# A change to a kernel

A Trainium2 kernel in raw Bass. Each change is traced through the code before it is run; then its result is given, and at the end why.

## The inputs

The reference program's inputs, by name, type and shape:

~~~text
x: float32 [2, 2048, 512]
ctx_1024: float32 [2, 77, 512]
L0_attn_W_in: float32 [1552, 512]
L0_attn_conv_w: float32 [1536, 4]
L0_attn_conv_b: float32 [1536]
L0_attn_A_param: float32 [16]
L0_attn_dt_bias: float32 [16]
L0_attn_W_out: float32 [512, 512]
L0_xattn_q_w: float32 [512, 512]
L0_xattn_q_b: float32 [512]
L0_xattn_k_w: float32 [512, 512]
L0_xattn_k_b: float32 [512]
L0_xattn_v_w: float32 [512, 512]
L0_xattn_v_b: float32 [512]
L0_xattn_o_w: float32 [512, 512]
L0_xattn_o_b: float32 [512]
L0_ffn_slot_query: float32 [1, 16, 512]
L0_ffn_d_Wq: float32 [512, 512]
L0_ffn_d_Wk: float32 [512, 512]
L0_ffn_d_Wv: float32 [512, 512]
L0_ffn_d_Wo: float32 [512, 512]
L0_ffn_d_bq: float32 [512]
L0_ffn_d_bk: float32 [512]
L0_ffn_d_bv: float32 [512]
L0_ffn_d_bo: float32 [512]
L0_ffn_c_Wq: float32 [512, 512]
L0_ffn_c_Wk: float32 [512, 512]
L0_ffn_c_Wv: float32 [512, 512]
L0_ffn_c_Wo: float32 [512, 512]
L0_ffn_c_bq: float32 [512]
L0_ffn_c_bk: float32 [512]
L0_ffn_c_bv: float32 [512]
L0_ffn_c_bo: float32 [512]
L0_ffn_e_ln_g: float32 [16, 512]
L0_ffn_e_ln_b: float32 [16, 512]
L0_ffn_e_W1: float32 [16, 512, 2048]
L0_ffn_e_b1: float32 [16, 2048]
L0_ffn_e_Wg: float32 [16, 512, 2048]
L0_ffn_e_bg: float32 [16, 2048]
L0_ffn_e_W2: float32 [16, 2048, 512]
L0_ffn_e_b2: float32 [16, 512]
~~~

## The kernel

This version passes the check below. Parts that the changes do not touch are left out, as marked.

~~~python
from contextlib import ExitStack
import concourse.bass as bass
import concourse.mybir as mybir
F32 = mybir.dt.float32
ALU = mybir.AluOpType
ACT = mybir.ActivationFunctionType
AX = mybir.AxisListType
P = 128
BATCH, SEQ, D = 2, 2048, 512
TOKENS = BATCH * SEQ
TILES = TOKENS // P
CHUNKS = SEQ // P
KC = D // P
HEADS = 16
HD = D // HEADS
HG = P // HD
GROUPS = HEADS // HG
# ... lines 18 to 22 left out
SLOTS = 16
SROWS = HEADS * SLOTS
SM = SROWS // P
# ... lines 26 to 28 left out
SCALE = float(HD) ** -0.5
NEG = -3.0e38
UNIT = 4096
UNITS = 6
FQ = F // 4
def broadcast(ap, shape):
    return ap.broadcast_to(shape)
BT = 2 * P
BLOCKS = SEQ // BT
# ... lines 38 to 44 stand in the diff
CONV0_AT = XT_AT - CT * BT
PROJ0_AT = CONV0_AT - CT * PROJ_W
CONV1_AT = PROJ0_AT - CT * BT
PROJ1_AT = CONV1_AT - CT * PROJ_W
class Stage:
    def __init__(self, nc, tag, arena=None, room=0, lends=False):
        self.nc, self.tag, self.stack, self.arena, self.room, self.used, self.taken, self.lends = nc, tag, ExitStack(), arena, room, 0, [], lends
    def __enter__(self):
        return self
    def __exit__(self, *a):
# ... lines 55 to 57 left out
        return self.stack.__exit__(*a)
    def sb(self, name, shape):
        size = 1
        for n in shape[1:]:
            size *= n
        if self.arena is not None and self.used + size <= self.room:
            flat = self.arena[0:shape[0], self.used:self.used + size]
            self.used += size
            return shaped(flat, shape)
        return self.stack.enter_context(self.nc.sbuf_tensor(f"{self.tag}_{name}", shape, F32))
    def banks(self, n=8):
        return [self.stack.enter_context(self.nc.psum_tensor(f"{self.tag}_bank{i}", [P, 512], F32)) for i in range(n)]
# ... lines 70 to 76 left out
ROWS = BATCH * SLOTS
# ... lines 78 to 85 left out
    def sb(self, shape):
        size = 1
        for n in shape[1:]:
            size *= n
        flat = self.space[0:shape[0], self.at:self.at + size]
        self.at += size
        assert self.at <= self.end
        return shaped(flat, shape)
def shaped(flat, shape):
    names = "abcd"[:len(shape) - 1]
    dims = dict(zip(names, shape[1:]))
    return flat.rearrange(f"p ({' '.join(names)}) -> p {' '.join(names)}", **dims)
def wait_later(eng, sem, value):
    if not isinstance(value, int) or value > 0:
        eng.wait_ge(sem, value)
# ... lines 101 to 110 stand in the diff
        pe.wait_ge(hold["xT_in"][b % 2], 16 * (b // 2 + 1))
    wait_later(pe, s["proj_out"], q - 1)
    for i, m in enumerate(PAIRS[q % NP]):
        for k in range(KC):
            last = nc.tensor.matmul(bank[:, i * BT:(i + 1) * BT], hold["win"][:, k, m * P:(m + 1) * P],
                                    hold["xT"][b % 2][:, k, :], start=(k == 0), stop=(k == KC - 1))
    last.then_inc(s["proj_done"], 1)
def take_pair(nc, act, hold, q, bank):
    s, b, taps, convb = hold["mix"], q // NP, hold["taps"], hold["convb"]
    m0 = PAIRS[q % NP][0]
    proj, conv = hold["proj"][b % 2], hold["conv"][b % 2]
    act.wait_ge(s["proj_done"], q + 1)
    if q >= 2 * NP:
        act.wait_ge(s["convCB"], cb_pairs(q - 2 * NP))
        act.wait_ge(s["y_done"], 2 * (b - 2) + 2)
    if b:
        act.wait_ge(s["proj_out"], q - NP + 1)
        nc.scalar.activation(proj[:, m0:m0 + 2, 0:HALO], hold["proj"][(b - 1) % 2][:, m0:m0 + 2, BT:BT + HALO], ACT.Copy).then_inc(s["halo_done"], 1)
    nc.scalar.activation(proj[:, m0:m0 + 2, HALO:], bank[:].rearrange("p (m t) -> p m t", m=2), ACT.Copy).then_inc(s["halo_done"], 1)
    for i in range(2):
        last = nc.scalar.activation(conv[:, m0 + i, :], bank[:, i * BT:(i + 1) * BT], ACT.Identity, bias=convb[:, m0 + i:m0 + i + 1], scale=taps[:, m0 + i, HALO:TAPS])
    last.then_inc(s["proj_out"], 1)
def halo_steps(q):
    return q + 1 + max(0, q + 1 - NP)
def weigh_taps(nc, act, hold, q):
    s, b, taps = hold["mix"], q // NP, hold["taps"]
    m0, n = PAIRS[q % NP][0], x_pairs(q)
    proj, product = hold["proj"][b % 2], hold["product"][(n - 1) % 2]
    act.wait_ge(s["halo_done"], halo_steps(q))
    wait_later(act, s["convX"], n - 2)
    if b == 0:
        act.wait_ge(s["halo_zeros"], 1)
    for k in range(HALO):
        for i in range(2):
            last = nc.scalar.activation(product[:, k, i, :], proj[:, m0 + i, k:k + BT], ACT.Copy, scale=taps[:, m0 + i, k:k + 1])
    last.then_inc(s["prod_done"], 1)
def add_taps(nc, pool, hold, q):
    s, b = hold["mix"], q // NP
    m0, n = PAIRS[q % NP][0], x_pairs(q)
    conv, product = hold["conv"][b % 2][:, m0:m0 + 2, :], hold["product"][(n - 1) % 2]
    pool.wait_ge(s["proj_out"], q + 1)
    pool.wait_ge(s["prod_done"], n)
    for k in range(HALO):
        if k:
            pool.wait_ge(s["convX_step"], 2 * (n - 1) + k)
        last = nc.gpsimd.tensor_tensor(conv, conv, product[:, k, :, :], ALU.add)
        last.then_inc(s["convX_step"] if k < HALO - 1 else s["convX"], 1)
def convolve(nc, dve, hold, q):
    s, b, taps = hold["mix"], q // NP, hold["taps"]
    m0, n = PAIRS[q % NP][0], cb_pairs(q)
    proj, conv = hold["proj"][b % 2], hold["conv"][b % 2]
    dve.wait_ge(s["proj_out"], q + 1)
    dve.wait_ge(s["halo_done"], halo_steps(q))
    if b == 0:
        dve.wait_ge(s["halo_zeros"], 1)
    for k in range(HALO):
        if k:
            dve.wait_ge(s["conv_step"], 2 * (n - 1) + k)
        for i in range(2):
            last = nc.vector.scalar_tensor_tensor(conv[:, m0 + i, :], proj[:, m0 + i, k:k + BT], taps[:, m0 + i, k:k + 1],
                                                  conv[:, m0 + i, :], ALU.mult, ALU.add)
        last.then_inc(s["conv_step"] if k < HALO - 1 else s["convCB"], 1)
def tables_stage(nc, io, hold):
    with Stage(nc, "tab", hold["arena"], PROJ0_AT, lends=True) as st:
        wdt = st.sb("wdt", [P, KC, HD])
# ... lines 176 to 179 left out
        zrelu = st.sb("zrelu", [P, BATCH, 512])
        zexp = zln = zabs
        arow = zrelu
# ... lines 183 to 197 left out
        wq, wkT = hold["q_w"], hold["o_w"]
        spare = Place(hold["space"], hold["rows_at"], hold["rows_at"] + 2048)
        ctxT = spare.sb([P, KC, BATCH * CTX])
        kb = st.sb("kb", [P, GROUPS])
        qb = st.sb("qb", [P, GROUPS])
# ... lines 203 to 209 stand in the diff
        M1, KBIAS = (bank[0], bank[1], bank[3], bank[4]), bank[5]
# ... lines 211 to 217 stand in the diff
        def small_loads(act):
            act.wait_ge(s["zeros"], 3)
            for q in range(QB):
                act.dma_start(bias[HD * q:HD * q + HEADS, :], io["dt_bias"].rearrange("(h o) -> h o", o=1)).then_inc(s["small"], 16)
                act.dma_start(apar[HD * q:HD * q + HEADS, :], io["A_param"].rearrange("(h o) -> h o", o=1)).then_inc(s["small"], 16)
        SMALL_AP = 2 * QB * 16
        with nc.Block() as block:
            @block.sync
            def _(sp):
# ... lines 227 to 243 left out
                sp.wait_ge(s["zeros"], 1)
# ... lines 245 to 248 left out
                sp.dma_start(hold["convb"][:], io["conv_b"]).then_inc(s["taps_in"], 16)
                weights_in(wv, io["v_w"], s["vw_in"])
                token_rows(2)
                sp.dma_start(vb[:], broadcast(io["v_b"].rearrange("(o n) -> o n", o=1), [CTX, D])).then_inc(s["vb_in"], 16)
                for i in range(3, 2 * KC):
# ... lines 254 to 260 stand in the diff
                weights_in(wkT, io["d_WkT"], s["kT_in"])
                mixer_tokens(1)
                weights_in(hold["wout"], io["WoutT"], hold["mixer_in"])
                sp.wait_ge(s["rates_out"], 1)
                for b in range(BATCH):
                    for i in range(2):
# ... lines 267 to 270 left out
            def _(pool):
                nc.gpsimd.memset(wdt[:], 0.0).then_inc(s["zeros"], 1)
                nc.gpsimd.memset(bias[:], 0.0).then_inc(s["zeros"], 1)
                nc.gpsimd.memset(apar[:], 0.0).then_inc(s["zeros"], 1)
                nc.gpsimd.memset(hold["ident"][:], 0.0).then_inc(s["zeros"], 1)
                nc.gpsimd.memset(tri[:], 1.0).then_inc(s["zeros"], 1)
                nc.gpsimd.memset(ones[:], 1.0).then_inc(s["zeros"], 1)
                nc.gpsimd.memset(hold["mask"][:], 0.0).then_inc(s["zeros"], 1)
                pool.wait_ge(s["zeros"], 7)
                nc.gpsimd.affine_select(out=hold["ident"][:], in_=hold["ident"][:], compare_op=ALU.not_equal, fill=1.0, base=0,
                                        pattern=[[-1, P]], channel_multiplier=1).then_inc(s["consts"], 1)
                nc.gpsimd.affine_select(out=tri[:], in_=tri[:], compare_op=ALU.is_ge, fill=0.0, base=0,
                                        pattern=[[1, P]], channel_multiplier=-1).then_inc(s["consts"], 1)
# ... lines 284 to 294 stand in the diff
                    b, k = i // KC, i % KC
                    pe.wait_ge(blk_in[i % 3], 16 * (i // 3 + 1))
                    for q in range(QB):
                        last = nc.tensor.matmul(bank[b][HD * q:HD * (q + 1), :], wdt[:, k, :], xblk[i % 3][:, q * 512:(q + 1) * 512],
                                                start=(k == 0), stop=(k == KC - 1))
                    last.then_inc(s["blk_used"], 1)
                def keep_busy(n):
                    for i in range(n):
                        nc.tensor.matmul(bank[6][:, 0:P], hold["ident"][:], hold["ident"][:], start=True, stop=True)
# ... lines 304 to 317 left out
                def turn_steps(b):
                    pe.wait_ge(s["kbd_done"], 1)
                    pe.wait_ge(s["consts"], 2)
                    pe.wait_ge(s["a_ready"], 2 - b)
                    for sub in range(4):
                        last = nc.tensor.transpose(bank[2 + b][:, sub * P:(sub + 1) * P], arow[:, b, sub * P:(sub + 1) * P], hold["ident"][:])
                    last.then_inc(s["a_turned"], 1)
                def project(q):
                    pe.wait_ge(win_in[q // 2], 16)
                    project_pair(nc, pe, hold, q, PROJ[q % 2])
                pe.wait_ge(s["consts"], 1)
                keep_busy(6)
                keys()
                project(0)
# ... lines 332 to 339 left out
                project(1)
# ... lines 341 to 343 left out
                project(2)
# ... lines 345 to 348 left out
                nc.tensor.matmul(bank[1][:], ones[:], atok[:], start=True, stop=True).then_inc(s["sums1"], 1)
                project(3)
                pe.wait_ge(s["exp_ready"], 1)
                pe.wait_ge(s["cum_ready"], 1)
                nc.tensor.matmul(bank[0][:], tri[:], neg[:], start=True, stop=True)
                nc.tensor.matmul(bank[1][:], ones[:], neg[:], start=True, stop=True).then_inc(s["sums2"], 1)
# ... lines 355 to 366 stand in the diff
                    for i in range(2):
                        last = nc.tensor.transpose(RATES[:, (2 * b + i) * P:(2 * b + i + 1) * P], rate[:, b, i * 8:(i + 1) * 8, :], hold["ident"][:])
                last.then_inc(s["rates_turned"], 1)
                pe.wait_ge(s["kT_in"], 16)
                pe.wait_ge(s["sq_ready"], 1)
                pe.wait_ge(s["norm_steps"], 1)
                for k in range(KC):
                    for g in range(GROUPS):
                        last = nc.tensor.matmul(M1[k][:, g * HG * SLOTS:(g + 1) * HG * SLOTS], wkT[:, g, k * P:(k + 1) * P],
                                                sqbd[:, g, :, :], start=True, stop=True)
                    last.then_inc(s["m1_ready"], 1)
                pe.wait_ge(s["rates_out"], 1)
                for g in range(GROUPS):
                    half = (g % 2) * HG * SLOTS
# ... lines 381 to 393 stand in the diff
                for b in range(BATCH):
                    act.wait_ge(s["blk_used"], KC * (b + 1))
                    nc.scalar.activation(zabs[:, b, :], bank[b][:], ACT.Abs, bias=bias[:]).then_inc(s["softplus"], 1)
                    act.wait_ge(s["softplus"], 2 * b + 1)
                    nc.scalar.activation(zexp[:, b, :], zabs[:, b, :], ACT.Exp, scale=-1.0).then_inc(s["softplus"], 1)
                    if b == 0:
                        take(1)
                for b in (1, 0):
                    act.wait_ge(s["softplus"], 2 * b + 2)
                    nc.scalar.activation(zln[:, b, :], zexp[:, b, :], ACT.Ln, bias=1.0).then_inc(s["logs"], 1)
                take(2)
                act.wait_ge(s["cum_ready"], 1)
                nc.scalar.activation(neg[:], cum[:], ACT.Exp, scale=-1.0).then_inc(s["exp_ready"], 1)
# ... lines 407 to 414 stand in the diff
                    act.wait_ge(s["m1_ready"], k + 1)
                    nc.scalar.activation(hold["m1"][:, k, :], M1[k][:, 0:SROWS], ACT.Copy).then_inc(s["m1_done"], 1)
            def running_sums(dve, sums, carry, out, first, before):
                def flat(x):
                    return x[:].rearrange("p b h c -> p (b h c)")
# ... lines 420 to 423 left out
                nc.vector.memset(carry[:, :, :, 0], 0.0).then_inc(s["carry_steps"], 1)
                dve.wait_ge(s["carry_steps"], first + 2)
                return nc.vector.tensor_tensor(flat(out), sums, flat(carry), ALU.add)
            @block.vector
            def _(dve):
# ... lines 429 to 434 stand in the diff
                for i in range(GROUPS // 2):
                    gs = slice(2 * i, 2 * i + 2)
                    last = nc.vector.tensor_tensor(hold["k"][:, :, gs, :].rearrange("p b g s -> p g b s"),
                                                   bank[2 + i][:].rearrange("p (g r) -> p g r", g=2)[:, :, 0:BATCH * CTX].rearrange("p g (b s) -> p g b s", b=BATCH),
                                                   broadcast(kb[:, gs].unsqueeze(2).unsqueeze(3), [P, 2, BATCH, CTX]), ALU.add)
                last.then_inc(s["kbd_done"], 1)
# ... lines 441 to 444 left out
                for b in range(BATCH):
                    dve.wait_ge(s["softplus"], 2 * b + 1)
                    nc.vector.tensor_scalar(zrelu[:, b, :], bank[b][:], bias[:], 0.0, ALU.add, ALU.max).then_inc(s["dt_steps"], 1)
                    dve.wait_ge(s["dt_steps"], 2 * b + 1)
                    nc.vector.tensor_scalar(zrelu[:, b, :], zrelu[:, b, :], apar[:], None, ALU.mult).then_inc(s["dt_steps"], 1)
                dve.wait_ge(s["dt_steps"], 2 * BATCH)
                for i, b in enumerate((1, 0)):
                    dve.wait_ge(s["logs"], i + 1)
                    nc.vector.scalar_tensor_tensor(arow[:, b, :], zln[:, b, :], apar[:], zrelu[:, b, :], ALU.mult, ALU.add).then_inc(s["a_ready"], 1)
# ... lines 454 to 459 left out
                convolve(nc, dve, hold, NX)
# ... lines 461 to 471 left out
                nc.vector.tensor_tensor(rate[:, 1, :, :].rearrange("p c (h g) -> p c g h", g=GROUPS), by_head(pos[:, 0, :, :]),
                                        by_head(rnorm[:]), ALU.mult).then_inc(s["tables_done"], 1)
                dve.wait_ge(s["q_ready"], 1)
                for h in range(HG):
                    r = slice(h * HD, (h + 1) * HD)
# ... lines 477 to 484 stand in the diff
MAGIC = 0x5F3759DF
def norm_stats(nc, sem, x, stats):
    for i in range(len(x)):
        last = nc.vector.bn_stats(stats[:, i, 0:6], x[i])
    last.then_inc(sem, 1)
# ... lines 490 to 495 left out
        last = nc.vector.bn_aggr(stats[:, i, 6:8], stats[:, i, 0:6])
# ... lines 497 to 509 left out
        last = nc.vector.scalar_tensor_tensor(y, t, 1.5, y, ALU.add, ALU.mult)
# ... lines 511 to 538 left out
        last = nc.vector.tensor_scalar(out[i], x[i], stats[:, i, 6:7], stats[:, i, 9:10], ALU.subtract, ALU.mult)
    return last
def mixer_parts(nc, io, hold, st):
# ... lines 542 to 544 left out
    scores = st.sb("scores", [P, HG, GROUPS, P])
# ... lines 546 to 552 left out
    bank, SC = hold["banks"], hold["score_banks"]
    PROJ, BTURN, XTURN, SCORE = bank[0:2], bank[2], bank[3], [SC[:, i, :] for i in range(4)]
# ... lines 555 to 559 left out
    rate_v = io["rates"].rearrange("(c h n) t -> c h n t", c=CHUNKS, h=HG)
    LAST = CHUNKS - 1
    LAST_PAIR = BLOCKS * NP - 1
    def load_turned(sp, b):
        sp.wait_ge(s["proj_done"], NP * (b - 1))
        sp.dma_start(hold["xT"][b % 2][:], io["xT"][:, b * BT:(b + 1) * BT].rearrange("(k p) n -> p k n", p=P)).then_inc(xT_in[b % 2], 16)
    def load_rates(sp, c):
        wait_later(sp, s["yT_done"], 2 * (c - 1))
        for h in range(HG):
            sp.dma_start(rateT[c % 2][h * HD:(h + 1) * HD, :, :], broadcast(rate_v[c, h].unsqueeze(0), [HD, BATCH * GROUPS, P])).then_inc(rate_in[c % 2], 16)
# ... lines 570 to 574 left out
        sp.dma_start(x1_v[c * P:(c + 1) * P, :, :], x1[c % 2][:]).then_inc(x1_stored[c % 2], 16)
    def outputs(c):
        return OUT if c < LAST else LAST_OUT
    def project(pe, q):
        if q <= LAST_PAIR:
            project_pair(nc, pe, hold, q, PROJ[q % 2])
# ... lines 581 to 593 stand in the diff
        last.then_inc(s["x_turned"], 1)
    def score(pe, c):
        at, conv = (c % 2) * P, hold["conv"][c // 2 % 2]
        wait_later(pe, s["res_done"], 2 * c)
        for g in range(GROUPS):
            for h in range(HG):
                r = slice(h * HD, (h + 1) * HD)
# ... lines 601 to 608 left out
    def weigh_steps(pe, c):
# ... lines 610 to 614 left out
        pe.wait_ge(s["scores_masked"], HG * c + HG)
        for g in range(GROUPS):
            for h in range(HG):
                hh = g * HG + h
                last = nc.tensor.matmul(Y[h * HD:(h + 1) * HD, g * P:(g + 1) * P], xs[:, hh * HD:(hh + 1) * HD], scores[:, h, g, :],
# ... lines 620 to 627 left out
    def take_b(act, c):
        act.wait_ge(s["b_turned"], c + 1)
        wait_later(act, s["state_done"], c)
        nc.scalar.activation(btok[:], BTURN[:], ACT.Copy).then_inc(s["btok_done"], 1)
    def take(act, q):
        if q <= LAST_PAIR:
            take_pair(nc, act, hold, q, PROJ[q % 2])
            if q % NP < NX:
                weigh_taps(nc, act, hold, q)
# ... lines 637 to 643 left out
    def weigh_x(dve, c):
        dve.wait_ge(s["x_turned"], c + 1)
        wait_later(dve, s["y_done"], c)
        nc.vector.tensor_tensor(xs[:].rearrange("p (h d) -> p h d", h=HEADS), XTURN[:].rearrange("p (h d) -> p h d", h=HEADS),
                                broadcast(hold["decay"][:, c, :].unsqueeze(2), [P, HEADS, HD]), ALU.mult).then_inc(s["xs_done"], 1)
    def mask_scores(dve, c):
        dve.wait_ge(s["scores_done"], c + 1)
        for h in range(HG):
            nc.vector.tensor_tensor(scores[:, h, :, :], SCORE[h].rearrange("p (g l) -> p g l", g=GROUPS),
                                    broadcast(hold["tri"][:].unsqueeze(1), [P, GROUPS, P]), ALU.mult).then_inc(s["scores_masked"], 1)
    def advance_state(dve, c):
        dve.wait_ge(s["y_done"], c + 1)
        dve.wait_ge(s["state_done"], c + 1)
        for h in range(HG):
            r = slice(h * HD, (h + 1) * HD)
            last = nc.vector.tensor_tensor(state[r, :, r], STATE[r, :].rearrange("p (g q) -> p g q", g=GROUPS)[:, :, r], state[r, :, r], ALU.add)
        last.then_inc(s["state_added"], 1)
    def rate_outputs(dve, c):
        dve.wait_ge(s["y_done"], c + 1)
        dve.wait_ge(rate_in[c % 2], 16 * HG * (c // 2 + 1))
# ... lines 664 to 680 left out
    return dict(load_turned=load_turned, load_rates=load_rates, load_residual=load_residual, store=store, project=project, turn=turn, score=score,
                add_to_state=add_to_state, weigh_steps=weigh_steps, project_out=project_out, take_b=take_b, take=take, normalise=normalise,
                weigh_x=weigh_x, mask_scores=mask_scores, advance_state=advance_state, rate_outputs=rate_outputs, residual=residual, norm=norm,
                state=state, x1_stored=x1_stored, last_pair=LAST_PAIR)
def ring_turn(n):
    return n - sum(at < n for at in EXTRA_AT)
# ... lines 687 to 703 left out
        sp.dma_start(dst.rearrange("p (q n) -> p q n", q=2), src.rearrange("o p q n -> (o p) q n")).then_inc(arrived, 16)
MIXER_OVER = 7
LATE_ROWS = {1: CHUNKS - 2, 2: CHUNKS - 1}
LATE_STORES = {2: CHUNKS - 2, 3: CHUNKS - 1}
SLOT_WEIGHTS = {4: ("dwv", "d_Wv"), 5: ("dwo", "d_Wo")}
# ... lines 709 to 716 stand in the diff
            combine = combine_parts(nc, io, hold, ct)
            cross_rows(nc, io, hold, ring, ring_in, st, first, slots, combine)
def cross_rows(nc, io, hold, ring, ring_in, st, first, slots, combine):
    wq, wo, qbias = hold["q_w"], hold["o_w"], hold["qbias"]
    space = hold["space"]
    b = Place(space, B_AT + UNIT // 2, C_AT)
# ... lines 723 to 744 left out
    SC, (TO, AV, TOK, SLOT) = hold["score_banks"], hold["banks"]
    mix = hold["mix"]
    scores = SC[:, :, 0:HG * CTX].rearrange("p i (h s) -> p i h s", s=CTX)
    probs = pr[:].rearrange("p (i h) s -> p i h s", i=HG)
    s = st.sems("ob_in", "zeros", "mix_turned", "x1T_done", "q_done", "qT_done", "sc_done", "masked", "top_done", "shifted", "exp_done",
# ... lines 750 to 764 left out
    def turn_x1(pe, t, u, half):
# ... lines 766 to 770 left out
        for k in range(KC):
            last = nc.tensor.transpose(TOK[:, k * P:(k + 1) * P], x1[u][:, k * P:(k + 1) * P], hold["ident"][:])
        last.then_inc(s["mix_turned"], 1)
    def queries(pe, t):
# ... lines 775 to 777 left out
        for g in range(GROUPS):
            for k in range(KC):
                last = nc.tensor.matmul(AV[:, g * P:(g + 1) * P], wq[:, k, g * P:(g + 1) * P], x1T[:, k, :],
                                        start=(k == 0), stop=(k == KC - 1))
        last.then_inc(s["q_done"], 1)
    def score(pe, t, b):
        pe.wait_ge(s["qT_done"], t + 1)
        if isinstance(t, int) and t == 0:
            pe.wait_ge(mix["scores_masked"], HG * CHUNKS)
        wait_later(pe, s["prT_done"], HG * t)
        for g in range(GROUPS):
            for h in range(HG):
                r = slice(h * HD, (h + 1) * HD)
                last = nc.tensor.matmul(SC[:, h, g * CTX:(g + 1) * CTX], qT[r, g, :], hold["k"][r, b, g, :], start=True, stop=True)
        last.then_inc(s["sc_done"], 1)
    def turn_probs(pe, t):
        pe.wait_ge(s["normed"], t + 1)
        for g in range(GROUPS):
            for h in range(HG):
                last = nc.tensor.transpose(SC[0:CTX, g, h * P:(h + 1) * P], pr[:, h * GROUPS + g, :], hold["ident"][:])
            last.then_inc(s["pr_turned"], 1)
    def weigh_values(pe, t, b):
        pe.wait_ge(s["qT_done"], min(t + 2, TILES) if isinstance(t, int) else t + 2)
        for g in range(GROUPS):
            pe.wait_ge(s["prT_done"], GROUPS * t + g + 1)
            for i in range(HG):
                h, r = g * HG + i, i * HD
                last = nc.tensor.matmul(AV[r:r + HD, g * P:(g + 1) * P], hold["v"][:, b, h * HD:(h + 1) * HD], prT[:, h, :],
# ... lines 806 to 823 left out
    def turn_x2(pe, t, u):
# ... lines 825 to 828 left out
        for k in range(KC):
            last = nc.tensor.transpose(out[:, k * P:(k + 1) * P], x2[u][:, k * P:(k + 1) * P], hold["ident"][:])
# ... lines 831 to 839 left out
    def turn_slots(pe, t):
        pe.wait_ge(s["slot_exp"], t + 1)
        wait_later(pe, s["sp_prT_done"], t)
        for m in range(SM):
            last = nc.tensor.transpose(slot_bank(t)[:, SROWS + m * P:SROWS + (m + 1) * P], sp_pr[:, m, :], hold["ident"][:])
# ... lines 845 to 847 left out
        for m, to in enumerate((TOK, TO)):
# ... lines 849 to 855 left out
    def take_x1T(act, t):
        act.wait_ge(s["mix_turned"], t + 1)
        wait_later(act, s["q_done"], t)
        nc.scalar.activation(x1T[:].rearrange("p k t -> p (k t)"), TOK[:], ACT.Copy).then_inc(s["x1T_done"], 1)
# ... lines 860 to 862 left out
    def take_x2T(act, t, u, half):
# ... lines 864 to 866 left out
        nc.scalar.activation(x2T[u][:].rearrange("p k t -> p (k t)"), turned_bank(t), ACT.Copy).then_inc(s["x2T_done"], 1)
# ... lines 868 to 878 left out
    def take_probsT(act, t):
        wait_later(act, s["av_done"], t)
        for g in range(GROUPS):
            act.wait_ge(s["pr_turned"], GROUPS * t + g + 1)
            nc.scalar.activation(prT[:, g * HG:(g + 1) * HG, :].rearrange("p h t -> p (h t)"), SC[0:CTX, g, :], ACT.Copy).then_inc(s["prT_done"], 1)
# ... lines 884 to 888 left out
    def take_slotsT(act, t):
        act.wait_ge(s["slot_turned"], t + 1)
        wait_later(act, s["z_done"], 2 * t)
        nc.scalar.activation(sp_prT[:], slot_bank(t)[:, SROWS:2 * SROWS], ACT.Copy).then_inc(s["sp_prT_done"], 1)
    def take_yT(act, t):
        act.wait_ge(s["av_done"], t + 1)
        wait_later(act, s["o_done"], t)
        nc.scalar.activation(yT[:].rearrange("p k t -> p (k t)"), AV[:], ACT.Copy).then_inc(s["yT_done"], 1)
    def take_scores(dve, t, causal):
        src = scores
        dve.wait_ge(s["sc_done"], t + 1)
        wait_later(dve, s["pr_turned"], HG * t)
        if causal:
            nc.vector.tensor_tensor(probs, src, broadcast(hold["mask"][:].unsqueeze(1).unsqueeze(2), [P, HG, GROUPS, CTX]), ALU.add).then_inc(s["masked"], 1)
            src = probs
            dve.wait_ge(s["masked"], 1 if t == 0 else 2)
        nc.vector.tensor_reduce(top[:].rearrange("p (i h) -> p i h", i=HG), src, AX.X, ALU.max).then_inc(s["top_done"], 1)
        dve.wait_ge(s["top_done"], t + 1)
        nc.vector.tensor_tensor(probs, src, broadcast(top[:].rearrange("p (i h) -> p i h", i=HG).unsqueeze(3), [P, HG, GROUPS, CTX]),
# ... lines 908 to 913 left out
    def slot_maxima(dve, t, b):
# ... lines 915 to 917 left out
        first = 3 * t
        nc.vector.tensor_reduce(tile_top[:], slot_bank(t)[:, 0:SROWS].rearrange("p (m t) -> p m t", m=SM), AX.X, ALU.max).then_inc(s["slot_step"], 1)
# ... lines 920 to 928 left out
    def denominators(dve, t):
        dve.wait_ge(s["exp_done"], t + 1)
        nc.vector.tensor_reduce(den[:], pr[:], AX.X, ALU.add).then_inc(s["den_done"], 1)
# ... lines 932 to 934 left out
    def slot_sums(dve, t, b):
        st_sum = hold["sum"][:, b, :]
# ... lines 937 to 944 left out
    def add_tokens(dve, t, b):
        if isinstance(t, int) and t == 0:
            dve.wait_ge(s["zeros"], 1)
# ... lines 948 to 983 left out
    with nc.Block() as block:
# ... lines 985 to 1026 left out
            sp.wait_ge(s["res_done"], TILES)
            slots["fetch_biases"](sp)
            store_x2(sp, LAST, 1)
            store_x2T(sp, LAST, 1)
            slots["stream"](sp)
            combine["feed"](sp)
# ... lines 1033 to 1039 stand in the diff
                first["score"](pe, c)
                first["project"](pe, q)
                first["add_to_state"](pe, c)
                first["weigh_steps"](pe, c)
                first["project"](pe, q + 1)
                first["project_out"](pe, c)
                first["project"](pe, q + 2)
# ... lines 1047 to 1097 left out
        def _(act):
            first["take"](act, NP)
            for c in range(END):
                q = 3 * c + NP + 1
                first["take_b"](act, c)
                first["take"](act, q)
                if c == END - 2:
                    first["take"](act, q + 1)
                if c:
                    first["normalise"](act, c - 1)
                if c != END - 2:
                    first["take"](act, q + 1)
                first["take"](act, q + 2)
# ... lines 1111 to 1153 left out
        def _(dve):
            nc.vector.memset(hold["top"][:], NEG)
            nc.vector.memset(hold["sum"][:], 0.0)
            dve.wait_ge(mix["zeros"], 1)
            def taps(q):
                if q <= MAIN and q % NP >= NX:
                    convolve(nc, dve, hold, q)
            for c in range(END):
                q = 3 * c + NP + 1
# ... lines 1163 to 1228 left out
        def _(pool):
            nc.gpsimd.memset(first["state"][:], 0.0).then_inc(mix["zeros"], 1)
            for q in range(NP, MAIN + 1):
                if q % NP < NX:
                    add_taps(nc, pool, hold, q)
# ... lines 1234 to 1236 left out
            def step(t, u, half, seq):
# ... lines 1238 to 1240 left out
                if isinstance(t, int) and t == 0:
                    pool.wait_ge(mix["res_done"], BATCH * CHUNKS)
                    nc.gpsimd.memset(hold["z"][:], 0.0).then_inc(s["zeros"], 1)
# ... lines 1244 to 1253 left out
def expert_parts(nc, io, hold, ring, ring_in, st):
# ... lines 1255 to 1262 left out
    aoT = d.sb([P, GROUPS, BATCH, SLOTS])
    o = d.sb([P, P])
    hT = d.sb([P, KC, ROWS])
    fold = d.sb([P, ROWS])
# ... lines 1267 to 1277 left out
    hold["kb2"] = d.sb([P, BATCH, GROUPS, HG * SLOTS])
# ... lines 1279 to 1295 left out
    kbd = shaped(gu[:], [P, GROUPS, BATCH, HG, SLOTS])
    vbd = shaped(guT[:].rearrange("p i r -> p (i r)"), [P, GROUPS, BATCH, HG, SLOTS])
    TO, AV, TOK, SLOT = hold["banks"]
    bank = hold["all_banks"] = [hold["score_banks"][:, i, :] for i in range(4)] + [AV, SLOT, TOK, TO]
    AO, WO = bank[5], bank[1]
    slot_w_in = hold["slot_w_in"]
    s = st.sems("dbv_in", "rows_in", "small_w_in", "kv_w_in", "cwq_in", "cwo_in", "zeros", "consts", "rsum_done", "zn_done", "shares_done",
# ... lines 1303 to 1334 left out
    def expert(pe, e, u, half):
        first = isinstance(e, int) and e == 0
# ... lines 1337 to 1357 left out
        for i in range(4):
            last = nc.tensor.transpose(bank[2][:, i * P:(i + 1) * P], gu[:].rearrange("r (p i) -> r i p", i=4)[:, i, :], hold["ident"][:])
# ... lines 1360 to 1452 left out
    def spread_bias(pool):
        pool.wait_ge(s["dbv_in"], 16)
        nc.gpsimd.tensor_copy(dbvb[:], broadcast(dbv[:].unsqueeze(2), [P, GROUPS, ROWS])).then_inc(s["zeros"], 1)
    def constants(pool):
        nc.gpsimd.memset(pick[:], 0.0).then_inc(s["zeros"], 1)
        nc.gpsimd.memset(fold[:], 0.0).then_inc(s["zeros"], 1)
        nc.gpsimd.memset(even[:], 0.0).then_inc(s["zeros"], 1)
        nc.gpsimd.memset(quarter[:], 0.0).then_inc(s["zeros"], 1)
        pool.wait_ge(s["zeros"], 5)
        q4 = quarter[:].rearrange("p q (b r) -> p q b r", b=BATCH)
        nc.gpsimd.affine_select(out=q4, in_=q4, compare_op=ALU.not_equal, fill=1.0, base=0,
                                pattern=[[-1, 4], [0, BATCH], [-4, SLOTS]], channel_multiplier=1).then_inc(s["consts"], 1)
        p4 = pick[:].rearrange("p e (b r) -> p e b r", b=BATCH)
        nc.gpsimd.affine_select(out=p4, in_=p4, compare_op=ALU.not_equal, fill=1.0, base=0,
                                pattern=[[1, EXPERTS], [0, BATCH], [-1, SLOTS]], channel_multiplier=0).then_inc(s["consts"], 1)
        for q in range(4):
            if q:
                pool.wait_ge(s["consts"], 2 * q + 2)
            nc.gpsimd.affine_select(out=fold[:], in_=fold[:], compare_op=ALU.not_equal, fill=1.0, base=-q * ROWS,
                                    pattern=[[-1, ROWS]], channel_multiplier=1).then_inc(s["consts"], 1)
            nc.gpsimd.affine_select(out=even[:], in_=even[:], compare_op=ALU.not_equal, fill=0.25, base=-q * ROWS,
                                    pattern=[[0, 4], [-1, ROWS]], channel_multiplier=1).then_inc(s["consts"], 1)
    def clear(pool):
        pool.wait_ge(s["small_w_in"], 4 * 16)
        nc.gpsimd.tensor_copy(cbqb[:], broadcast(cbq[:].unsqueeze(2), [P, GROUPS, P])).then_inc(s["zeros"], 1)
        wait_done(pool, EXPERTS)
        nc.gpsimd.memset(kbd[:], 0.0).then_inc(s["zeros"], 1)
        nc.gpsimd.memset(vbd[:], 0.0).then_inc(s["zeros"], 1)
    def keep_busy(pe, n, into=2):
        for i in range(n):
            nc.tensor.matmul(bank[into][:, 0:P], hold["ident"][:], hold["ident"][:], start=True, stop=True)
    def turn_tokens(pe, b):
        for m in range(SM):
            i = b * SM + m
            pe.wait_ge(s["zn_done"], i + 1)
            for k in range(KC):
                last = nc.tensor.transpose(bank[i][:, k * P:(k + 1) * P], hold["z"][:, b, m, k * P:(k + 1) * P], hold["ident"][:])
            last.then_inc(s["slots_pe"], 1)
    def attend(pe, b, groups):
        half = HG * SLOTS
# ... lines 1493 to 1504 left out
    def output_bias(pe):
        pe.wait_ge(slot_w_in, 2 * 16)
        pe.wait_ge(s["zeros"], 1)
# ... lines 1508 to 1511 left out
    def multiply(pe):
# ... lines 1513 to 1520 left out
        for i in range(2):
            keep_busy(pe, 4)
            pe.wait_ge(s["ln_step"], (2, 4)[i])
            if i == 0:
                pe.wait_ge(s["consts"], 10)
# ... lines 1526 to 1528 left out
        nc.tensor.transpose(bank[6][:, 0:KC * ROWS], h, hold["ident"][:]).then_inc(s["slots_pe"], 1)
        experts(pe, lambda e, u, half: expert(pe, e, u, half))
        nc.tensor.matmul(bank[5][:, 0:KC * ROWS], o[:], hold["ident"][:], start=True, stop=False, skip_group_check=True)
        keep_busy(pe, 2)
        pe.wait_ge(s["tail_dve"], Y4_DONE)
        for k in range(KC):
            last = nc.tensor.matmul(bank[5][:, k * ROWS:(k + 1) * ROWS], y4.rearrange("r (j k) -> r k j", k=KC)[:, k, :], fold[:],
# ... lines 1536 to 1545 left out
        for src, bk, ready, count in ((k4, bank[4], s["tail_act"], K4_OUT), (v4, bank[5], s["tail_dve"], V4_OUT)):
            pe.wait_ge(ready, count)
            for g in range(GROUPS):
                last = nc.tensor.matmul(bk[:, g * ROWS:(g + 1) * ROWS], src[:, g * P:(g + 1) * P], fold[:], start=True, stop=True)
# ... lines 1550 to 1557 left out
        pe.wait_ge(s["zeros"], 6)
# ... lines 1559 to 1562 left out
    def value_outputs(pe):
        pe.wait_ge(s["cwo_in"], 16)
        pe.wait_ge(s["tail_dve"], VBD_DONE)
        half = HG * SLOTS
# ... lines 1567 to 1574 left out
    def own_rows(hh):
        r = slice(hh * HD, (hh + 1) * HD)
        return r, AO[r, :].rearrange("p (gb h q) -> p gb h q", h=HG, q=SLOTS)[:, :, hh, :].rearrange("p (g b) q -> p g b q", g=GROUPS)
    def take_tokens(act, b):
        for m in range(SM - b):
            act.wait_ge(s["slots_pe"], b * SM + m + 1)
            nc.scalar.activation(znT[:, :, b, m * P:(m + 1) * P], bank[b * SM + m][:].rearrange("p (k r) -> p k r", k=KC),
                                 ACT.Copy).then_inc(s["znT_done"], 1)
    def activate_all(act):
        act.wait_ge(s["slots_pe"], AO_DONE)
        for hh in (2, 3):
            r, src = own_rows(hh)
            last = nc.scalar.activation(aoT[r, :, :, :], src, ACT.Copy)
# ... lines 1588 to 1590 left out
        nc.scalar.activation(k4[:], bank[6][:], ACT.Copy).then_inc(s["tail_act"], 1)
        for k in range(KC):
            act.wait_ge(s["tail_pe"], M2_DONE + k + 1)
            nc.scalar.activation(hold["m2"][:, :, k, :].rearrange("p b (g r) -> p g b r", g=GROUPS),
                                 bank[k][:].rearrange("p (g b r) -> p g b r", g=GROUPS, b=BATCH), ACT.Copy).then_inc(s["tail_act"], 1)
        act.wait_ge(s["tail_pe"], KB_DONE)
        nc.scalar.activation(hold["kb2"][:].rearrange("p b g r -> p g b r"), bank[6][:].rearrange("p (g b r) -> p g b r", g=GROUPS, b=BATCH),
                             ACT.Copy, scale=SCALE).then_inc(s["tail_act"], 1)
    def invert_sums(dve, b):
        nc.vector.reciprocal(rsum[:, b, :], hold["sum"][:, b, :]).then_inc(s["rsum_done"], 1)
# ... lines 1601 to 1617 left out
    def normalise(dve):
# ... lines 1619 to 1627 left out
        dve.wait_ge(s["consts"], 10)
# ... lines 1629 to 1677 left out
        dve.wait_ge(s["zeros"], 8)
        for src, dst, bias_, ready in ((bank[4], kbd, cbk, K_DONE), (bank[5], vbd, cbv, V_DONE)):
            dve.wait_ge(s["tail_pe"], ready)
            for hh in range(HG):
                r = slice(hh * HD, (hh + 1) * HD)
                last = nc.vector.tensor_tensor(dst[r, :, :, hh, :], src[r, 0:GROUPS * ROWS].rearrange("p (g b q) -> p g b q", g=GROUPS, b=BATCH),
                                               broadcast(bias_[r, :].unsqueeze(2).unsqueeze(3), [HD, GROUPS, BATCH, SLOTS]), ALU.add)
# ... lines 1685 to 1701 left out
def combine_parts(nc, io, hold, st):
# ... lines 1703 to 1715 left out
    bank = hold["all_banks"]
# ... lines 1717 to 1739 left out
    def turn(pe, i, u):
        pe.wait_ge(s["normed"], i + 1)
        wait_later(pe, s["prT_done"], i - 1)
        for j in range(T2):
            for m in range(SM):
                at = (j * SM + m) * P
                last = nc.tensor.transpose(TURNED[u][:, at:at + P], pr[u][:, j, m * P:(m + 1) * P], hold["ident"][:])
# ... lines 1747 to 1754 left out
    def take_scores(dve, i, u, b):
# ... lines 1756 to 1761 left out
        nc.vector.tensor_reduce(top[u][:], sc[u][:].rearrange("p t (h q) -> p (t h) q", q=SLOTS), AX.X, ALU.max).then_inc(s["top_done"], 1)
    def denominators(dve, i, u):
        dve.wait_ge(s["exp_done"], i + 1)
        nc.vector.tensor_reduce(den[:], pr[u][:].rearrange("p t (h q) -> p (t h) q", q=SLOTS), AX.X, ALU.add).then_inc(s["den_done"], 1)
# ... lines 1766 to 1787 left out
    def take_turned(act, i, u):
        act.wait_ge(s["pr_turned"], i + 1)
        wait_later(act, s["o_done"], T2 * (i - 1))
        nc.scalar.activation(prT[u][:].rearrange("p t m r -> p (t m r)"), TURNED[u][:], ACT.Copy).then_inc(s["prT_done"], 1)
# ... lines 1792 to 1797 left out
    def softmax_shift(pool, i, u):
        pool.wait_ge(s["top_done"], i + 1)
        wait_later(pool, s["pr_turned"], i - 1)
        nc.gpsimd.tensor_tensor(pr[u][:].rearrange("p t (h q) -> p (t h) q", q=SLOTS), sc[u][:].rearrange("p t (h q) -> p (t h) q", q=SLOTS),
                                broadcast(top[u][:].unsqueeze(2), [P, T2 * HEADS, SLOTS]), ALU.subtract).then_inc(s["shifted"], 1)
    def softmax_norm(pool, i, u):
        pool.wait_ge(s["rden_done"], i + 1)
        nc.gpsimd.tensor_tensor(pr[u][:].rearrange("p t (h q) -> p (t h) q", q=SLOTS), pr[u][:].rearrange("p t (h q) -> p (t h) q", q=SLOTS),
                                broadcast(rden[u][:].unsqueeze(2), [P, T2 * HEADS, SLOTS]), ALU.mult).then_inc(s["normed"], 1)
# ... lines 1807 to 1900 left out
def decoder_layer(nc, io):
    with Stage(nc, "all") as keep:
        ring = keep.sb("ring", [P, UNITS, UNIT])
        ring_in = [nc.alloc_semaphore(f"ring_in{i}") for i in range(UNITS)]
        hold = dict(
            arena=ring[:].rearrange("p u n -> p (u n)"),
            ident=keep.sb("ident", [P, P]),
# ... lines 1908 to 1910 left out
            sum=keep.sb("sum", [P, BATCH, SM]),
# ... lines 1912 to 1927 left out
        with Stage(nc, "att") as att:
# ... lines 1929 to 1940 left out
            with Stage(nc, "mxw") as mxw:
# ... lines 1942 to 1947 left out
                hold["decay"] = a.sb([P, CHUNKS, HEADS])
                hold["xT"] = [shaped(hold["arena"][:, XT_AT + i * KC * BT:XT_AT + (i + 1) * KC * BT], [P, KC, BT]) for i in range(2)]
                hold["conv"] = [shaped(hold["arena"][:, at:at + CT * BT], [P, CT, BT]) for at in (CONV0_AT, CONV1_AT)]
                hold["proj"] = [shaped(hold["arena"][:, at:at + CT * PROJ_W], [P, CT, PROJ_W]) for at in (PROJ0_AT, PROJ1_AT)]
                hold["product"] = [w[:].rearrange("p k n -> p (k n)")[:, 0:HALO * 2 * BT].rearrange("p (k m t) -> p k m t", k=HALO, m=2) for w in (hold["dwv"], hold["dwo"])]
                hold["xT_in"] = mxw.pair("xT_in")
                hold["mixer_in"] = mxw.sem("mixer_in")
                hold["mix"] = mxw.sems(*MIXER_SEMS)
                tables_stage(nc, io, hold)
                tokens_stage(nc, io, hold, ring, ring_in)
INPUTS = {"conv_w": "L0_attn_conv_w", "conv_b": "L0_attn_conv_b", "A_param": "L0_attn_A_param", "dt_bias": "L0_attn_dt_bias",
          "q_w": "L0_xattn_q_w", "q_b": "L0_xattn_q_b", "k_w": "L0_xattn_k_w", "k_b": "L0_xattn_k_b", "v_w": "L0_xattn_v_w",
          "v_b": "L0_xattn_v_b", "o_w": "L0_xattn_o_w", "o_b": "L0_xattn_o_b"}
for _n in ("d_Wq", "d_Wv", "d_Wo", "d_bq", "d_bk", "d_bv", "c_Wk", "c_Wv", "c_Wo", "c_bq", "c_bk", "c_bv", "c_bo",
           "e_W1", "e_b1", "e_Wg", "e_bg", "e_W2"):
    INPUTS[_n] = "L0_ffn_" + _n
def kernel(**inputs):
# ... lines 1965 to 1974 left out
    slot = np.asarray(inputs["L0_ffn_slot_query"]).reshape(SLOTS, D)
    rows = [slot] + [np.broadcast_to(np.asarray(inputs["L0_ffn_" + n]), (SLOTS, D)) for n in ("d_bo", "e_ln_g", "e_ln_b")] + [np.asarray(inputs["L0_ffn_e_b2"]).reshape(SLOTS, D)]
    rows = np.stack([np.tile(r.reshape(1, SLOTS, P, 4), (BATCH, 1, 1, 1)).transpose(3, 0, 1, 2).reshape(P, P) for r in rows], axis=1)
    arrays["slot_rows"] = np.ascontiguousarray(rows)
    arrays["slotT"] = np.ascontiguousarray(slot.T)
# ... lines 1980 to 1985 left out
    io = {name: nc.dram_tensor(f"in_{name}", a.shape, F32, kind="ExternalInput").ap() for name, a in arrays.items()}
# ... lines 1987 to 1994 left out
~~~

## The check

Each version is built for the chip and then run in the instruction-level simulator with its race detector on. The run must end, and the outputs must be finite and agree with the reference within bounds. A version can fail by a data race, a semaphore race, a deadlock, NaN or inf, wrong values, a read of memory that it has not written, or a refusal by the build. The simulator fills memory that was never written with NaN and refuses most reads of bytes that still belong to an earlier tile.

## Change 1, to the kernel above

~~~diff
--- before.py
+++ after.py
@@ -38,7 +38,7 @@
 PAIRS = ((8, 9), (10, 11), (0, 1), (2, 3), (4, 5), (6, 7))
 NP = len(PAIRS)
 NX = 2
-NCB = NP - NX
+POOL_FIRST = (3, 4)
 PROJ_W = HALO + BT
 ARENA = UNITS * UNIT
 XT_AT = ARENA - 2 * KC * BT
@@ -101,10 +101,12 @@
 MIXER_SEMS = ("zeros", "halo_zeros", "proj_done", "proj_out", "halo_done", "tap_done", "conv_step", "convCB", "prod_done", "convX_step", "convX",
               "b_turned", "btok_done", "x_turned", "xs_done", "scores_done", "scores_masked", "state_done",
               "state_added", "y_done", "yT_done", "out_done", "res_done", "ln_step", "stats_done", "x1_done")
+def on_pool(q):
+    return q % NP < NX or q in POOL_FIRST
 def cb_pairs(q):
-    return NCB * (q // NP) + max(0, q % NP - NX + 1)
+    return sum(not on_pool(i) for i in range(q + 1))
 def x_pairs(q):
-    return NX * (q // NP) + min(q % NP + 1, NX)
+    return sum(on_pool(i) for i in range(q + 1))
 def project_pair(nc, pe, hold, q, bank):
     s, b = hold["mix"], q // NP
     if q % NP == 0:
@@ -203,7 +205,9 @@
         bk = st.sb("bk", [P, GROUPS])
         vb = st.sb("vb", [CTX, D])
         vtok = hold["v"]
-        slotT = st.sb("slotT", [P, KC, SLOTS])
+        slotT = st.sb("slotT", [P, KC, HD])
+        fold = st.sb("fold", [P, SLOTS])
+        q_parts = zrelu[:, 0, :]
         sqbd = spare.sb([P, GROUPS, HG, SLOTS])
         bank = st.banks()
         PROJ, RATES = bank[6:8], bank[5]
@@ -211,7 +215,7 @@
         s = st.sems("consts", "zeros", "small", "wdt_in", "ctx_in", "kb_in", "kw_in", "vw_in", "qw_in", "kT_in", "vb_in", "slot_in", "taps_in", "blk_used",
                     "dt_ready", "softplus", "logs", "dt_steps", "a_ready", "a_turned", "atok_ready", "cum_ready", "exp_ready",
                     "sums1", "sums2", "carry_steps", "norm_steps", "tables_ready", "tables_done", "rates_turned", "rates_out", "rates_stored", "k_ready", "v_ready", "vtok_ready",
-                    "q_ready", "sq_ready", "m1_ready", "kbias_ready", "kbd_done", "m1_done")
+                    "q_parted", "q_taken", "fold_ready", "q_ready", "sq_ready", "m1_ready", "kbias_ready", "kbd_done", "m1_done")
         blk_in = [st.sem(f"blk_in{i}") for i in range(3)]
         win_in = [st.sem(f"win_in{i}") for i in range(3)]
         QB = SEQ // 512
@@ -254,7 +258,8 @@
                     token_rows(i)
                 projection_weights(1)
                 projection_weights(2)
-                sp.dma_start(slotT[:], io["slotT"].rearrange("(k p) n -> p k n", p=P)).then_inc(s["slot_in"], 16)
+                sp.wait_ge(s["zeros"], 9)
+                sp.dma_start(slotT[:, :, 0:SLOTS], io["slotT"].rearrange("(k p) n -> p k n", p=P)).then_inc(s["slot_in"], 16)
                 for dst, src in ((qb, io["d_bq"]), (bk, io["d_bk"])):
                     sp.dma_start(dst[:], src).then_inc(s["slot_in"], 16)
                 weights_in(wq, io["d_Wq"], s["qw_in"])
@@ -284,11 +289,13 @@
                 nc.gpsimd.affine_select(out=hold["mask"][:], in_=hold["mask"][:], compare_op=ALU.is_ge, fill=NEG, base=0,
                                         pattern=[[-1, CTX]], channel_multiplier=1).then_inc(s["consts"], 1)
                 nc.gpsimd.memset(sqbd[:], 0.0).then_inc(s["zeros"], 1)
+                nc.gpsimd.memset(slotT[:], 0.0).then_inc(s["zeros"], 1)
                 nc.gpsimd.memset(hold["proj"][0][:, :, 0:HALO], 0.0).then_inc(hold["mix"]["halo_zeros"], 1)
                 pool.wait_ge(s["consts"], 2)
                 nc.gpsimd.tensor_copy(hold["tri"][:], tri[:]).then_inc(s["consts"], 1)
-                for q in range(NX):
-                    add_taps(nc, pool, hold, q)
+                for q in range(NP):
+                    if on_pool(q):
+                        add_taps(nc, pool, hold, q)
             @block.tensor
             def _(pe):
                 def step_sizes(i):
@@ -355,12 +362,15 @@
                 project(4)
                 pe.wait_ge(s["qw_in"], 16)
                 pe.wait_ge(s["slot_in"], 3 * 16)
+                for k in range(KC):
+                    last = nc.tensor.matmul(bank[3][k * HD:(k + 1) * HD, :], slotT[:, k, :], wq[:, k, :], start=True, stop=True)
+                last.then_inc(s["q_parted"], 1)
+                project(5)
+                pe.wait_ge(s["fold_ready"], 1)
+                pe.wait_ge(s["q_taken"], 1)
                 for g in range(GROUPS):
-                    for k in range(KC):
-                        last = nc.tensor.matmul(bank[2][:, g * SLOTS:(g + 1) * SLOTS], wq[:, k, g * P:(g + 1) * P], slotT[:, k, :],
-                                                start=(k == 0), stop=(k == KC - 1))
+                    last = nc.tensor.matmul(bank[2][:, g * SLOTS:(g + 1) * SLOTS], q_parts[:, g * P:(g + 1) * P], fold[:], start=True, stop=True)
                 last.then_inc(s["q_ready"], 1)
-                project(5)
                 pe.wait_ge(s["tables_done"], BATCH)
                 pe.wait_ge(s["vtok_ready"], BATCH)
                 for b in range(BATCH):
@@ -381,13 +391,14 @@
                     last = nc.tensor.matmul(KBIAS[half:half + HG * SLOTS, g // 2:g // 2 + 1], sqbd[:, g, :, :], bk[:, g:g + 1],
                                             start=True, stop=True)
                 last.then_inc(s["kbias_ready"], 1)
+                project_pair(nc, pe, hold, NP, PROJ[0])
             @block.scalar
             def _(act):
                 small_loads(act)
                 act.wait_ge(s["small"], SMALL_AP)
                 def take(q):
                     take_pair(nc, act, hold, q, PROJ[q % 2])
-                    if q < NX:
+                    if on_pool(q):
                         weigh_taps(nc, act, hold, q)
                 act.wait_ge(s["taps_in"], 2 * 16)
                 take(0)
@@ -407,8 +418,11 @@
                 nc.scalar.activation(pos[:], cum[:], ACT.Exp).then_inc(s["exp_ready"], 1)
                 act.wait_ge(s["exp_ready"], 1)
                 nc.scalar.activation(hold["decay"][:], neg[:, 0, :, :].rearrange("p h c -> p c h"), ACT.Copy).then_inc(s["tables_ready"], 1)
-                for q in range(3, NP):
-                    take(q)
+                take(3)
+                take(4)
+                act.wait_ge(s["q_parted"], 1)
+                nc.scalar.activation(q_parts, bank[3][:], ACT.Copy).then_inc(s["q_taken"], 1)
+                take(5)
                 act.wait_ge(s["rates_turned"], 1)
                 nc.scalar.activation(rateT[:].rearrange("p i t -> p (i t)"), RATES[:], ACT.Copy).then_inc(s["rates_out"], 1)
                 for k in range(KC):
@@ -429,6 +443,8 @@
                 nc.vector.memset(within[:], 1.0).then_inc(s["carry_steps"], 1)
                 dve.wait_ge(s["carry_steps"], 1)
                 nc.vector.memset(within[:, :, :, 0], 0.0).then_inc(s["carry_steps"], 1)
+                dve.wait_ge(s["consts"], 1)
+                nc.vector.tensor_reduce(fold[:], hold["ident"][:].rearrange("p (k j) -> p j k", k=KC)[:, 0:SLOTS, :], AX.X, ALU.add).then_inc(s["fold_ready"], 1)
                 dve.wait_ge(s["small"], SMALL_AP)
                 dve.wait_ge(s["kb_in"], 16)
                 dve.wait_ge(s["k_ready"], 1)
@@ -477,8 +493,7 @@
                     last = nc.vector.tensor_tensor(sqbd[r, :, h, :], bank[2][r, 0:GROUPS * SLOTS].rearrange("p (g q) -> p g q", g=GROUPS),
                                                    broadcast(qb[r, :].unsqueeze(2), [HD, GROUPS, SLOTS]), ALU.add)
                 last.then_inc(s["sq_ready"], 1)
-                for q in range(NX + 1, NP):
-                    convolve(nc, dve, hold, q)
+                convolve(nc, dve, hold, NP - 1)
                 dve.wait_ge(s["kbias_ready"], 1)
                 nc.vector.tensor_scalar(hold["kbias"][:], KBIAS[:, 0:SM], SCALE, None, ALU.mult).then_inc(s["tables_done"], 1)
 LN_STEPS = 14
@@ -581,13 +596,13 @@
     def turn(pe, c):
         b, at = c // 2, (c % 2) * P
         conv = hold["conv"][b % 2]
-        pe.wait_ge(s["convCB"], NCB * (b + 1))
+        pe.wait_ge(s["convCB"], cb_pairs(NP * (b + 1) - 1))
         wait_later(pe, s["state_added"], c)
         if c < LAST:
             for g in range(GROUPS):
                 last = nc.tensor.transpose(BTURN[:, g * P:(g + 1) * P], conv[:, 4 + g, at:at + P], hold["ident"][:])
             last.then_inc(s["b_turned"], 1)
-        pe.wait_ge(s["convX"], NX * (b + 1))
+        pe.wait_ge(s["convX"], x_pairs(NP * (b + 1) - 1))
         wait_later(pe, s["yT_done"], 2 * c)
         for g in range(GROUPS):
             last = nc.tensor.transpose(XTURN[:, g * P:(g + 1) * P], conv[:, 8 + g, at:at + P], hold["ident"][:])
@@ -709,8 +724,9 @@
 FIRST_UNITS = {6: 0, 7: 1, CHUNKS - 2: 2, CHUNKS - 1: 3, CHUNKS: 4, CHUNKS + 1: 5}
 def tokens_stage(nc, io, hold, ring, ring_in):
     with Stage(nc, "mix", hold["arena"], PROJ1_AT) as mt:
-        hold["banks"] = mt.banks(4)
         hold["score_banks"] = mt.stack.enter_context(nc.psum_tensor("mix_scores", [P, HG, 512], F32))
+        b_turn, x_turn, *proj = mt.banks(4)
+        hold["banks"] = proj + [b_turn, x_turn]
         first = mixer_parts(nc, io, hold, mt)
         with Stage(nc, "crs") as st, Stage(nc, "exp") as et, Stage(nc, "cmb") as ct:
             slots = expert_parts(nc, io, hold, ring, ring_in, et)
@@ -1033,7 +1049,6 @@
         @block.tensor
         def _(pe):
             pe.wait_ge(mix["zeros"], 1)
-            first["project"](pe, NP)
             for c in range(END):
                 q = 3 * c + NP + 1
                 first["turn"](pe, c)
~~~

### Trace

1. The diff, hunk by hunk.
- Constants: `NCB` goes, `POOL_FIRST = (3, 4)` comes.
- `on_pool`, `cb_pairs`, `x_pairs`: targets for `convCB`, `convX`, `conv_step`, `convX_step`, `prod_done`, and the product slot index.
- Tables buffers: `slotT` [P, KC, 32], new `fold` [P, 16], `q_parts` over `zrelu[:, 0, :]`.
- Semaphores `q_parted`, `q_taken`, `fold_ready`.
- Sync: `zeros >= 9` before the `slotT` load, now into columns 0:16.
- Pool: memset of `slotT`; `add_taps` for each `on_pool` pair.
- PE: slot queries as four 32-row products in `bank[3]`, folded into `bank[2]`; `project(5)` between; pair NP projected at the end of the tables block.
- ACT: `take` goes by `on_pool`; copy of `bank[3]` between `take(4)` and `take(5)`.
- DVE: `fold` by a reduce of `ident`; only `convolve(NP - 1)` at the end.
- `turn`: new targets.
- `tokens_stage`: PSUM allocation order, `hold["banks"]`. Its PE block loses `project(NP)`.

2. Counts. `on_pool` is true for 0, 1, 3, 4, false for 2, 5, so `x_pairs` gives 1, 2, 2, 3, 4, 4 and `cb_pairs` 0, 0, 1, 1, 1, 2. From q = 6 on, only q%6 in {0, 1} is on the pool: x_pairs(6) = 5, x_pairs(7) = 6, cb_pairs(8) = 3, cb_pairs(11) = 6. The tokens code still tests `q % NP < NX` in `take` and the pool loop, and `q % NP >= NX` in `taps`; these agree with `on_pool` there. Last block b = 7: x_pairs(47) = 4 + 14 = 18, cb_pairs(47) = 2 + 28 = 30, the increments that the loops make. No call is left with a name that the diff removed in the printed lines.

3. Step semaphores. With three halo taps each pair gives two step increments. Vector: q=2 has n=1 and waits `conv_step` 1, 2; q=5 has n=2 and waits 3, 4, after 2 from q=2. Then q=8 has n=3 and waits 5, 6. Pool: q = 0, 1, 3, 4 have n = 1..4, waits up to 8; q=6 waits 9, 10. Each wait names the engine's own immediately preceding increment.

4. Product slots. q=3 writes `product[0]` and waits `convX` n-2 = 1, so pair 0's adds have read it. q=4 writes `product[1]` after `convX` 2; q=6 writes `product[0]` after `convX` 3. The pool waits `proj_out` q+1 and `prod_done` n before each. Closed by `wait_later(act, s["convX"], n - 2)`.

5. Buffer reuse two blocks on. `take_pair` at q=15 waits `convCB` cb_pairs(3) = 1, which says nothing of pair 3 on the pool. Is conv[0] channels 2, 3 free? The next line waits `y_done` 2*(2-2)+2 = 2; output of chunk 1 follows `turn`, which waits `convX` x_pairs(5) = 4. Closed by the `y_done` wait, as it is for q=12, 13.

6. `turn(0)`. It waits `convCB` 2, then transposes `conv[:, 4 + g, ...]`. Channels 4, 5 are pair 4, now added by the pool, and the `convX` wait comes only after those transposes. Within one block of code this would be a race. Pair 4 of block 0 is added inside the tables `nc.Block()`, though, and `turn(0)` stands in the next one. The tokens pool begins with a memset of `first["state"]`, and its stage is handed the arena from offset 0 that the tables stage used, with no wait at all; DVE and PE likewise enter with no wait for the last PSUM readers (`m1_done`, `kbias`). That construction needs the end of the block to join all engines. The Stage exit and Block joins are not printed, but no other reading fits these unguarded writes. For b >= 1 channels 4 and 5 are on Vector (q = 10) and `convCB` 6 covers them. The suspicion closes on the block boundary, which carries some risk.

7. `slotT`. Memset is the ninth `zeros`: seven, `sqbd` 8, `slotT` 9, all from the pool. Sync waits 9, then loads columns 0:16; the PE waits `slot_in` 48 for all three loads. Columns 16:32 stay zero, so all of the product is written and finite. The pool reaches the ninth increment without anything from sync's later instructions: no cycle. Growth is 256 + 64 bytes.

8. The parts. Out `bank[3][32k:32k+32, :]`, lhsT [128, 32], rhs `wq[:, k, :]` [128, 512]: one bank, starts at 0/32/64/96. Each has `start=True`; the Trainium skill's PSUM page limits the clearing to the quadrants written, and nothing is accumulated here anyway. Different column tiles may use one bank on disjoint partitions.

9. Who still reads `bank[3]`? It held keys (`kbd_done`) and the turned `arow` of b=1. The `atok` products run earlier on PE and need that evacuation; the exact wait is in left-out lines 341 to 348. `vtok_ready` is waited only later; the values' bank is not printed either. The sole later writer is M1[2], after `q_taken`. No fault is shown.

10. `q_parts`. `zrelu[:, 0, :]` is `arow` of b=0; its last printed reader is `turn_steps(0)` on PE. ACT writes after `q_parted`, which PE raises on a later matmul, and matmuls complete in program order. Aliases in lines 183 to 197 are not visible. PE reads after `q_taken`.

11. `fold`. The view "p (k j) -> p j k" with k=4 has j=32; the first 16 j summed over k give 1 where p % 32 == j and p % 32 < 16. Then `q_parts.T @ fold` at (d, j) is the sum over k of row 32k + j: the old result. The Vector waits `consts` 1, the pool's `ident` select; SBUF input, fp32 output, legal. PE waits `fold_ready`. Output columns g*16 in `bank[2]` match what `sqbd` reads.

12. Order in the tables block. PE: project(4), parts, project(5) (needs `proj_out` 4, from take(3)), then `q_taken`. ACT: take(3) needs `convX` 1, take(4) needs `convX` 2, then `q_parted`, copy, take(5). The pool needs only ACT's products. Vector's `q_ready` wait depends on PE, which waits for no later Vector work: `fold_ready` is raised near the start of its program. No cycle.

13. Early pair 6. It waits `xT_in[1]` 16, loaded by `mixer_tokens(1)` on sync in this block, and `proj_out` 5, so pair 4 has left bank 6. All `win` was used already. `proj_done` becomes 7; `take(act, NP)` waits 7. `load_turned` for b=2 waits 6, before overwriting `xT[0]`.

14. Does the result survive the stage change? Tables banks are 0..7, PROJ[0] = 6. Tokens allocate `mix_scores` (0-3), then four: `b_turn` 4, `x_turn` 5, `proj` 6, 7. `hold["banks"]` = [6, 7, 4, 5], so PROJ[0] is bank 6 again, and pair 7 uses bank 7. This needs the allocator to hand freed banks out in address order, which the reordering is made for. The bytes are read under another tensor's name; raw Bass issues nothing at allocation, so memory itself is not refilled. Whether the read check goes by name is the open risk. No printed instruction writes bank 6 in between: `turn(0)` writes 4 and 5, `score` 0-3. `mixer_parts` and `cross_rows` unpack the list in the same roles, each a whole bank.

15. Weighing. Counts, folding algebra and orders close. The riskiest access is ACT's read of bank 6 in `take(act, NP)`, closed by `proj_done` 7 and the allocation order. Next are the early B transposes, closed by the block join, and the reuse of `bank[3]` and `zrelu`, partly in left-out lines. The forecast is a pass; should it fail, a read under a new tensor's name or a race is likeliest.

Verdict before the run: it passes the check (chance of passing: 73 in 100).

### Result

The version read memory that it had not written, or went out of bounds.

~~~text
RuntimeError: Attempt to read data for psum tensor mix_bank2 (id: 12) accessed memory that's potentially conflicting with
  - tab_bank6 (line 69, 
~~~

## Trying a fix

Step 14 left this risk open: `mix_bank2` is `proj[0]` in `tokens_stage`, while `tab_bank6` is `PROJ[0]`, written by the early `project_pair` for pair 6. The message, cut after "line 69", refuses the read across tensors. One tensor must outlive both stages, keeping the early projection.

~~~diff
--- before.py
+++ after.py
@@ -210,5 +210,5 @@
         q_parts = zrelu[:, 0, :]
         sqbd = spare.sb([P, GROUPS, HG, SLOTS])
-        bank = st.banks()
+        bank = st.banks(6) + hold["proj_banks"]
         PROJ, RATES = bank[6:8], bank[5]
         M1, KBIAS = (bank[0], bank[1], bank[3], bank[4]), bank[5]
@@ -726,6 +726,5 @@
     with Stage(nc, "mix", hold["arena"], PROJ1_AT) as mt:
         hold["score_banks"] = mt.stack.enter_context(nc.psum_tensor("mix_scores", [P, HG, 512], F32))
-        b_turn, x_turn, *proj = mt.banks(4)
-        hold["banks"] = proj + [b_turn, x_turn]
+        hold["banks"] = hold["proj_banks"] + mt.banks(2)
         first = mixer_parts(nc, io, hold, mt)
         with Stage(nc, "crs") as st, Stage(nc, "exp") as et, Stage(nc, "cmb") as ct:
@@ -1969,4 +1968,5 @@
                 hold["mixer_in"] = mxw.sem("mixer_in")
                 hold["mix"] = mxw.sems(*MIXER_SEMS)
+                hold["proj_banks"] = mxw.banks(2)
                 tables_stage(nc, io, hold)
                 tokens_stage(nc, io, hold, ring, ring_in)
~~~

Both stages now take the projection banks from `mxw`, so ACT reads pair 6 from the tensor that the PE wrote, after `proj_done` 7. Each stage holds eight banks: 2 + 6 in the tables, 2 + 4 + 2 in the tokens. List order is unchanged. The remaining risks are hidden behind the first fault: aliases of `zrelu` or `bank[3]` in left-out lines, and a race in the token stage. A pass is likely. Chance of passing: 83 in 100.

The patched version passed the check.

The pass confirms that the cross-tensor read was the fault and that the early pair 6 fits the counts and semaphores; the patched version was not run on a chip. The patch makes the two projection banks outlive both stages. It adds no wait and moves no instruction: the program does the same work in the same order, through one allocation instead of two. It replaces the change's reordering of the token stage's banks and keeps the rest of the change. The three edits were tested only together.

## Why change 1 failed

The deciding rule is the check's own: the simulator refuses most reads of bytes that still belong to an earlier tile, and being at the right address does not transfer them. Before the change `first["project"](pe, NP)` stood in the tokens PE block, so pair 6 was written and read through one allocation.

At the same address a chip would find the data. `take_pair` waits `proj_done` 7, and the printed PE code writes that bank next with pair 8, which waits `proj_out` 7. The only objection shown is the checker's; the failing version was not run on a chip.

The trace in hindsight. Step 14 reached the place and left it open: "Whether the read check goes by name is the open risk." It reasoned that "raw Bass issues nothing at allocation, so memory itself is not refilled", which answers whether the value survives, not whether the read is allowed. The check states that the simulator "refuses most reads of bytes that still belong to an earlier tile". The printed code showed two allocations, `bank = st.banks()` and `mt.banks(4)`, and no write through the second before ACT's read.

Step 15 then called the access closed "by `proj_done` 7 and the allocation order". The semaphore gives order and the allocation gives the address; neither gives ownership.

Recounting steps 2, 3 and 7 gives the same figures: 18 and 30 for the last targets, step waits up to 8 in the tables block with the three halo taps that step 3 takes (the value of `HALO` is in left-out lines), 256 + 64 bytes of growth. No other fault was named, and the patched version keeps the early pair 6.

To carry over. When a change moves a write into an earlier stage and leaves its read in a later one, check that both go through one allocation that outlives both stages. Matching addresses and a correct semaphore do not satisfy this checker for most reads.
